# A change to a kernel

A Trainium2 kernel in raw Bass. Each change is traced through the code before it is run; then its result is given, and at the end why.

## The inputs

The reference program's inputs, by name, type and shape:

~~~text
L0_attn_z: float32 [4, 512, 128]
L0_attn_Wqkv: float32 [128, 384]
L0_attn_Wout: float32 [128, 128]
L0_ffn_centroids: float32 [8, 128]
L0_ffn_Wp: float32 [128, 128]
L0_ffn_bp: float32 [128]
L0_ffn_W1: float32 [8, 128, 512]
L0_ffn_b1: float32 [8, 512]
L0_ffn_W2: float32 [8, 512, 128]
L0_ffn_b2: float32 [8, 128]
L1_attn_Wq: float32 [128, 128]
L1_attn_bq: float32 [128]
L1_attn_Wk: float32 [128, 8]
L1_attn_bk: float32 [8]
L1_attn_Wv: float32 [128, 8]
L1_attn_bv: float32 [8]
L1_attn_Wo: float32 [128, 128]
L1_attn_bo: float32 [128]
L1_ffn_w_gate: float32 [352, 128]
L1_ffn_w_up: float32 [352, 128]
L1_ffn_w_down: float32 [128, 352]
~~~

## The kernel

This version passes the check below. Parts that the changes do not touch are left out, as marked.

~~~python
from contextlib import ExitStack
import concourse.bass as bass
import numpy as np
from concourse import mybir
F32 = mybir.dt.float32
BF16 = mybir.dt.bfloat16
F32R = mybir.dt.float32r
I32 = mybir.dt.int32
ALU = mybir.AluOpType
ACT = mybir.ActivationFunctionType
AX = mybir.AxisListType
P = 128
B, T, D = 4, 512, 128
NB = T // P
NT = B * NB
H, DK = 16, 8
HG = 4
G = H // HG
VW = 32
E, F, FC = 8, 512, 4
HALVES = 2
TH = NT // HALVES
NTL = 2 * TH + E - 1
XG, YB = 4, 3
I = 352
BLK = 16
TERMS = 6
SR = TERMS * DK
MR = SR
KR = P
SCALE = float(DK) ** -0.5
NEG = -1e30
EPS_LN = 1e-5
MAX_NORM, EPS_BALL, CLIP = 0.95, 1e-7, 0.99
S_BANK = (0, 2)
ST_BANK = (4, 5)
O_BANK = 6
M_BANK = 7
S_UNITS = [(3, (0, 1)), (3, (2, 3)), (2, (0, 1)), (2, (2, 3)), (1, (0, 1, 2, 3)), (0, (0, 1, 2, 3))]
NS = len(S_UNITS)
KB_AT = {0: (0, 512), 1: (512, 384), 3: (896, 128), 2: (1024, 256)}
PW = 1280
NV = 2 * HG + HG // 2
ALONE = 2 * NS
def warm(layer, s, g):
    return s == 0 and (layer == 0 or g >= 2)
# ... lines 47 to 72 left out
            def scores(*units):
                return [(n, s, g, u) for u in units for n in ("S",) + ("WARM",) * warm(layer, s, g) if s < B]
            def turned_scores(*units):
                return [("ST", s - 1, g, u) for u in units if 1 <= s <= B]
            def between(v):
                return [(n, b, k, 0) for n, b, k in misc[v] if 0 <= b < B]
# ... lines 79 to 88 left out
ROUTING = ["LN", "NORM", "XT", "XH", "SQ", "DOT", "R0", "R1", "RA", "RB", "R2", "R3", "R4", "CNT", "RANK", "POS"]
def routing_order(b):
    return [(n, b, 0, 0) for n in ROUTING]
def pairs(name, b, n, tile=0):
    return (name, b, n, tile)
def experts_order():
    rounds = []
    last = HALVES * NTL
    for k in range(-2, last + 1):
# ... lines 98 to 102 left out
        if 0 <= k + 1 < last:
            o.append(("H", k + 1, 0, 0))
        if 0 <= k < last:
            o.append(("HT", k, 0, 0))
        if k >= 1:
            o.append(("Y", k - 1, 0, 0))
        n = k + 2 + XG
        late = [NTL + 2 * (n - NTL - 2), NTL + 2 * (n - NTL - 2) + 1] if NTL + 2 <= n < NTL + 4 else []
        if n < last and not NTL <= n < NTL + XG:
            late = [n]
        o += [("XG", m, 0, 0) for m in late]
        rounds.append(o)
    return rounds
LONE = 6
def fp4_order():
    pairs = NB // 2
    def hidden(m):
        b, t = m // pairs, 2 * (m % pairs)
        if 2 * m < LONE:
            return [("GU", b, t, 0), ("HH", b, t, 0), ("GU", b, t + 1, 0), ("HH", b, t + 1, 0)], []
        return [("GU", b, t, 0), ("GU", b, t + 1, 0)], [("HH", b, t, 0), ("HH", b, t + 1, 0)]
    def rest(m):
        b, k = m // pairs, m % pairs
        return [("HT", b, 2 * k, 0), ("HT", b, 2 * k + 1, 0), ("DN", b, k, 0)]
    o = [("XT", 0, 0, 0), ("LN", 1, 0, 0)] + hidden(0)[0]
    for m in range(B * pairs):
        b, k = m // pairs, m % pairs
        if k == pairs - 1 and b + 1 < B:
            o.append(("XT", b + 1, 0, 0))
            if b and b + 2 < B:
                o.append(("LN", b + 2, 0, 0))
        made, read = hidden(m + 1) if m + 1 < B * pairs else ([], [])
        if k == 0 and b < 2:
            o += [(n, b + 1, 0, 0) for n in ("NORM", "QX")]
        o += made + [("QH", b, k, 0)]
        o += read
        if m > 1:
            o.append(("DA", (m - 2) // pairs, (m - 2) % pairs, 0))
        if m:
            o += rest(m - 1)
        if k == pairs - 1 and b + 2 < B:
            o += [(n, b + 2, 0, 0) for n in (("NORM", "QX") if b else ("LN",))]
    m = B * pairs - 1
    return o + rest(m) + [("DA", n // pairs, n % pairs, 0) for n in (m - 1, m)]
def merged(one, two):
    at = [((i + 0.5) / len(one), 0, i) for i in range(len(one))] + [((i + 0.5) / len(two), 1, i) for i in range(len(two))]
    return [(one, two)[w][i] for _, w, i in sorted(at)]
def network_order():
    def of(stage, steps):
        return [(stage, *step) for step in steps]
    def upto(steps, mark):
        at = steps.index(mark)
        return steps[:at], steps[at:]
    def setup(*names):
        return [("SETUP", n, 0, 0, 0) for n in names]
    (first0, steps0), (first1, steps1) = attention_order(0), attention_order(1)
    o = of("A0", first0[:1]) + setup("QKCOLS") + of("A0", first0[1:2]) + setup("CLEAR")
    before, after = upto(of("A0", first0[2:]), ("A0", "LN", 1, 0, 0))
    o += before + setup("ROWS", "COLS", "CENT", "CENTP", "CENTT", "CNORM") + after + setup("ONES", "LOAD")
    o += of("A0", steps0[0]) + setup("BROWS") + merged(of("A0", steps0[1]), [("SETUP", "LOADE", e, 0, 0) for e in range(E)])
    def flat(lists):
        return [step for r in lists for step in r]
    route = [of("M", routing_order(b)) for b in range(B)]
    scatter, gather = ([[("M", *pairs(n, b, m)) for m in range(2 * NB)] for b in range(B)] for n in ("SCAT", "GATH"))
    weights = [("SETUP", "WS", e, 0, 0) for e in range(E)]
    zeros = [("SETUP", "FILL", n, 0, 0) for n in range(HALVES * NTL)]
    first, rest = upto(of("A0", steps0[2]), ("A0", "WO", 0, 0, 0))
    o += merged(first, zeros[:NTL]) + rest[:1]
    last, rest3 = upto(of("A0", steps0[3]), ("A0", "S", 3, 3, 0))
# ... lines 172 to 179 left out
    def put(r, *steps):
        with_round[r] += of("M", steps)
# ... lines 182 to 220 left out
def network(nc, z, wqkv, wout, cent, wp, bp, w1, b1, w2, b2, wq, bq, wk, bk, wv, bv, wo, bo,
            wg, wu, wd, rope_q, rope_k, pick, out):
    ctx = ExitStack()
    with ctx:
        def sb(name, shape, dt=F32):
            return ctx.enter_context(nc.sbuf_tensor(name, shape, dt))
        def sem(name):
            return ctx.enter_context(nc.semaphore(name))
        ps = ctx.enter_context(nc.psum_tensor("ps", [P, 8, 512], F32))
# ... lines 230 to 238 left out
        ident = sb("ident", [P, P])
        identb = sb("identb", [P, P], BF16)
        fixed = sb("fixed", [P, 3])
# ... lines 242 to 299 left out
        earlier = sb("earlier", [P, P], BF16)
# ... lines 301 to 333 left out
        qs = sb("qs", [P, 3, 2, 48])
        w2f = w2_sb[:].rearrange("p e c n -> p (e c n)")
        gs = w2f[:, 0:2 * I].rearrange("p (s c) -> p s c", s=2)
        hh = w2f[:, 2 * I:6 * I].rearrange("p (s t c) -> p s t c", s=2, t=2)
        hq = w2f[:, 6 * I:(6 + NB) * I].rearrange("p (t c) -> p t c", t=NB)
        stf = stA_all[:].rearrange("p c h t -> p (c h t)").bitcast(F32)
        tmp_h = stf[:, 0:8 * I].rearrange("p (m s c) -> p m s c", m=2, s=2)
# ... lines 341 to 344 left out
        dst = nc.dram_tensor("stack_scratch", [B, 2, TERMS, D, T], BF16).ap()
        w1i = nc.dram_tensor("w1_scratch", [E, P, F], F32).ap()
        xs_d = [nc.dram_tensor(f"pairs_scratch{hf}", [NTL * P, D], F32).ap() for hf in range(HALVES)]
        ys_d = [nc.dram_tensor(f"outs_scratch{hf}", [NTL * P, D], F32).ap() for hf in range(HALVES)]
        dmx = nc.dram_tensor("max_scratch", [B, G, 3, HG, T], BF16).ap()
# ... lines 350 to 358 left out
        M = {n: sem(n + "_m") for n in "xsplit wsplit wupper xnT xh xhT sq dot roots r_a r_b cnt rank rkd pos xtt h ge ht hT y yb acc".split()}
        R = {n: sem(n + "_r") for n in "xs xq hb xnT gu si hh hq ht hqT dn done".split()}
# ... lines 361 to 367 left out
        dve_seq = sem("dve_seq")
# ... lines 369 to 371 left out
        def link(eng, ins):
            which, s = ("dve", dve_seq) if eng is nc.vector else ("pool", pool_seq)
            cnt[which] += 1
            ins.then_inc(s, 1)
            eng.wait_ge(s, cnt[which])
        N = {n: sem(n) for n in ("stat", "norm", "rstd", "xt")}
        both = ("xnT q k v qhi khi qrest krest qmid kmid split vraw va store "
                "sc maxd mt negm mpart st ex pv oTs ot on ont onTs wo xdone").split()
        rotary = "qs ks qf kf qsum ksum kacc kparts rotq rotk bias".split()
        A = []
# ... lines 382 to 384 left out
        def stored(layer, i):
            return mstore[i % 2], 16 * (layer * B * G // 2 + i // 2 + 1)
        loads = {n: [sem(f"{n}{g}") for g in range(G)] for n in ("loadA", "loadB", "mload")}
        STORES = (6, 3)
        NLA = (2, 1)
        def loaded(layer, b):
            return 16 * (NLA[0] * B * layer + NLA[layer] * (b + 1))
        def attention_sync(sp, layer, name, b, g, u):
# ... lines 393 to 400 left out
            elif name == "SPLITK":
                if layer == 0:
                    sp.wait_ge(a["split"], 2 * b + 2)
                    for g0, g1, w in ((0, 3, 0), (3, 5, 1), (5, 6, 2)):
                        sp.dma_start(dst[b, 1, g0:g1].rearrange("g p t -> p g t"),
                                     part[:, 1, w:w + 1, :].broadcast_to([P, g1 - g0, T])).then_inc(a["store"], 16)
            elif name in ("LOADA", "LOADB"):
                st, ld, used, per = (stA, "loadA", "sc", NS) if name == "LOADA" else (stB, "loadB", "st", NV)
# ... lines 409 to 428 left out
        def score_pair(layer, n):
            return S_BANK[0 if layer and n <= ALONE else n % 2]
        def attention_tensor(pe, take, layer, name, b, g, u):
            a = A[layer]
            i = b * G + g
            if name == "S":
# ... lines 435 to 450 left out
                for m, j in enumerate(heads):
# ... lines 452 to 455 left out
                    if m % per == per - 1:
                        diagonal = ps[:, bank, 0:per * w].rearrange("p (h k) -> p h k", k=w)[:, :, w - P:w]
                        last = pe.matmul(diagonal, identb[:], mask_qk[:].unsqueeze(1).broadcast_to([P, per, P]),
                                         start=False, stop=True)
                last.then_inc(a["sc"], 1)
            elif name == "ST":
                n = i * NV + u
# ... lines 463 to 469 left out
                if n >= 2:
                    pe.wait_ge(a["ex"], n - 1)
                bank = ps[:, ST_BANK[n % 2], :]
                todo = ([(u // 2, 0, 0)], [(u // 2, 1, 0), (u // 2, 3, 384)])[u % 2] if u < 2 * HG else [
# ... lines 474 to 487 left out
            elif name == "PV":
                pe.wait_ge(a["ex"], (i + 1) * NV)
                if i == 0 and layer == 0:
                    pe.wait_ge(made, MADE)
# ... lines 492 to 508 left out
            elif name == "XT":
                pe.wait_ge(N["norm"], 2 * B * layer + b + 1)
                take(a["xnT"], b + 1)
                for t in range(NB):
                    last = pe.transpose(misc[:, t * P:(t + 1) * P], xn[:, t, :], ident[:])
                last.then_inc(N["xt"], 1)
            elif name in ("Q", "QS", "K", "KS"):
                if b == 0 and layer == 0:
# ... lines 517 to 522 left out
                m = w.shape[1]
                pe.matmul(misc[0:m, :], w[:], xnT[:], start=True, stop=True).then_inc(a[name.lower()], 1)
            elif name == "V":
                take(a["vraw"], b + 1)
# ... lines 527 to 550 left out
        def powers(g, u):
            if u >= 2 * HG:
                j = 2 * (u - 2 * HG)
                return pT[:, g % 2, j:j + 2, 1024:PW]
            return pT[:, g % 2, u // 2, u % 2 * 512:(u % 2 + 1) * 512]
        def diagonal_blocks(row, u):
            if u >= 2 * HG:
                return row.rearrange("p (h c) -> p h c", h=2)[:, :, 0:P]
            return row.rearrange("p (a c) -> p a c", a=NB)[:, 0:(1, NB)[u % 2]:3, :]
        def attention_scalar(act, layer, name, b, g, u):
            a = A[layer]
            i = b * G + g
            if name == "ST":
# ... lines 564 to 572 left out
                if u >= 2 * HG:
                    src = src.rearrange("p (h c) -> p h c", h=2)
                act.activation(dst_, src, ACT.Exp, scale=SCALE).then_inc(a["ex"], 1)
            elif name == "MT":
                act.wait_ge(a["mt"], i + 1)
                if i >= 2:
                    act.wait_ge(*stored(layer, i - 2))
                elif layer:
                    act.wait_ge(*stored(0, B * G - 2 + i))
                act.activation(mrow[32 * (g % 2):32 * (g % 2) + 3 * HG, :], misc[0:3 * HG, :], ACT.Copy).then_inc(a["negm"], 1)
            elif name == "XT":
                act.wait_ge(N["xt"], 2 * B * layer + b + 1)
                if b:
                    act.wait_ge(a["v"], b)
                act.activation(xnT[:], misc[:], ACT.Copy).then_inc(a["xnT"], 1)
            elif name in ("Q", "K") and layer == 0:
                act.wait_ge(a[name.lower()], b + 1)
                if b:
                    act.wait_ge(a["store"], 16 * STORES[0] * b)
                act.activation(part[:, "QK".index(name), 0, :], misc[:], ACT.Copy).then_inc(a[name.lower() + "hi"], 1)
            elif name in ("QH", "KH"):
                c, m = "QK".index(name[0]), (P, SR)[name == "KH"]
# ... lines 595 to 599 left out
                elif layer:
                    act.wait_ge(A[0]["store"], 16 * STORES[0] * B)
                act.activation(part[0:m, c, 0, :], q32[0:m, 2 * c, :], ACT.Copy).then_inc(a[name[0].lower() + "hi"], 1)
            elif name in ("QM", "KM"):
                c, m = "QK".index(name[0]), (P, SR)[layer and name == "KM"]
                act.wait_ge(a[name[0].lower() + "rest"], b + 1)
                act.activation(part[0:m, c, 1, :], rest_of(layer, c)[0:m], ACT.Copy).then_inc(a[name[0].lower() + "mid"], 1)
            elif name == "V" and layer == 0:
                act.wait_ge(a["v"], b + 1)
                if b >= 2:
                    act.wait_ge(a["va"], b - 1)
                act.activation(vraw[:, b % 2].rearrange("p n d -> p (n d)"), misc[:], ACT.Copy).then_inc(a["vraw"], 1)
            elif name == "PV":
                act.wait_ge(a["pv"], i + 1)
                if i:
                    act.wait_ge(a["ot"], i)
                act.activation(oT[:], ps[:, O_BANK, :], ACT.Copy).then_inc(a["oTs"], 1)
            elif name == "ONT":
                act.wait_ge(a["ont"], b + 1)
                if b:
                    act.wait_ge(a["wo"], b)
                act.activation(onT, misc[:], ACT.Copy).then_inc(a["onTs"], 1)
        def rest_of(layer, c):
            return q32[:, (c, 2 * c + 1)[layer], :]
        def attention_vector(dve, layer, name, b, g, u):
# ... lines 625 to 633 left out
            elif name == "QS":
                dve.wait_ge(a["qs"], b + 1)
                nc.vector.scalar_tensor_tensor(rot[:, 1, :], misc, cols[:, 2:3], rq[:, 1, :], ALU.add,
                                               ALU.mult).then_inc(a["rotq"], 1)
# ... lines 638 to 655 left out
            elif name == "V" and layer:
# ... lines 657 to 659 left out
                nc.vector.tensor_tensor(vraw1[:, b % 2], misc[:, 0:NB * DK].rearrange("p (t c) -> p t c", t=NB),
                                        bvb[:].unsqueeze(1).broadcast_to([P, NB, DK]), ALU.add).then_inc(a["vraw"], 1)
                dve.wait_ge(a["kparts"], b + 1)
                link(nc.vector, nc.vector.tensor_scalar(kA[0:SR, b, :], part[0:SR, 1, 0, :], pick_sb[:, 0:1], None, ALU.mult))
# ... lines 664 to 667 left out
            elif name == "S":
                qb, heads = S_UNITS[u]
                n = i * NS + u
                if u == 0 and i >= 2:
                    dve.wait_ge(a["mpart"], i - 1)
                dve.wait_ge(a["sc"], n + 1)
                w = (qb + 1) * P
                nh = len(heads)
# ... lines 676 to 680 left out
                else:
                    src = ps[:, pair, :].rearrange("p (h k) -> p h k", k=w)
                nc.vector.tensor_reduce(mx[:, g % 2, qb, heads[0]:heads[0] + nh], src, AX.X, ALU.max).then_inc(a["maxd"], 1)
            elif name == "MP":
                dve.wait_ge(a["maxd"], (i + 1) * NS)
# ... lines 686 to 711 left out
        def attention_gpsimd(pool, layer, name, b, g, u):
# ... lines 713 to 736 left out
            elif name == "VA":
# ... lines 738 to 740 left out
                if layer:
                    pool.wait_ge(N["norm"], 2 * B * layer + b + 1)
                    xs = x[:, b * NB:(b + 1) * NB, :]
                    nc.gpsimd.tensor_tensor(xs, xs, bob[:].unsqueeze(1).broadcast_to([P, NB, D]), ALU.add).then_inc(a["bias"], 1)
                if layer == 0:
                    nc.gpsimd.tensor_copy(vA[:, :, :, 0:DK], vraw[:, b % 2].rearrange("p n (h c) -> p n h c", h=H)).then_inc(a["va"], 1)
                else:
                    nc.gpsimd.tensor_copy(vA[:, :, 0, 0:DK], vraw1[:, b % 2]).then_inc(a["va"], 1)
        def setup_sync(sp, name, c):
            if name == "LOAD":
                sp.wait_ge(cleared, 3)
                sp.dma_start(stB[MR:MR + 3, 1], fill[:].unsqueeze(1).broadcast_to([3, 2 * HG, T])).then_inc(ld_fill, 16)
            elif name == "FILL":
                if c == 0:
                    sp.wait_ge(cleared, 4)
                    sp.wait_ge(ld_fill, 16)
                sp.dma_start(xs_d[c // NTL][c % NTL * P:(c % NTL + 1) * P, :].rearrange("(p n) d -> p n d", p=P // 2),
                             b1r[P // 2:P, 0:D].bitcast(F32).unsqueeze(1).broadcast_to([P // 2, 2, D])).then_inc(ld_fill, 16)
            elif name == "LOADE":
                if c == 0:
# ... lines 761 to 764 left out
            elif name == "LOADX":
                sp.wait_ge(ld_e, 32)
                sp.wait_ge(scat, 16 * 2 * TH)
                sp.wait_ge(N["xt"], B + 2)
                for e in range(E - 2, E):
                    sp.dma_start(w2_sb[:, e], w2[e].rearrange("(c p) n -> p c n", p=P)).then_inc(ld_e, 16)
# ... lines 771 to 776 left out
        def setup_tensor(pe, take, name, c):
            bank = setup["su_bank"]
            if name == "COLS":
# ... lines 780 to 782 left out
                for k, (row, n) in enumerate(((0, P), (2, P), (3, P), (5, SR), (6, SR))):
                    last = pe.matmul(misc[0:n, k:k + 1], rows[0:1, row, 0:n], ones[0:1, 0:1], start=True, stop=True)
                last.then_inc(bank, 1)
            elif name == "CENTT":
                take(setup["su_took"], 2)
                pe.wait_ge(setup["su_cent"], 4)
                pe.transpose(misc[:, 0:E], csq[:], ident[0:E, 0:E]).then_inc(bank, 1)
            elif name == "CNORM":
                take(setup["su_took"], 3)
                pe.matmul(misc[:, 0:E], ones[:], cpT2[:], start=True, stop=True).then_inc(bank, 1)
            elif name == "TW":
                pe.wait_ge(setup["su_wq"], c + 1)
                take(setup["su_took"], 4 + c)
                for r in range(3):
                    m = min(P, I - r * P)
                    if c < 2:
                        last = pe.transpose(misc[:, r * P:r * P + m], w_in[0:m, c, r, :], ident[0:m, 0:m])
                    else:
                        last = pe.transpose(misc[0:m, r * P:(r + 1) * P], w_dn[:, r * P:r * P + m], ident[:])
                last.then_inc(bank, 1)
        def block_scales(v, n, sc, inv):
            link(nc.vector, nc.vector.tensor_reduce(sc, v.rearrange("p (k c) -> p k c", c=BLK), AX.X, ALU.max,
                                                    apply_absolute_value=True))
            tiny, below_one = (fixed[:, k:k + 1].broadcast_to(sc.shape) for k in range(2))
            link(nc.vector, nc.vector.scalar_tensor_tensor(sc, sc, 1.0 / 6.0, tiny, ALU.mult, ALU.max))
            link(nc.vector, nc.vector.reciprocal(inv, sc))
            return nc.vector.tensor_tensor(inv, inv, below_one, ALU.mult)
        def binades(v, n, inv, tmp):
            y, m = (tmp[:, k, 0:n] for k in range(2))
            link(nc.vector, nc.vector.tensor_tensor(y.rearrange("p (k c) -> p k c", c=BLK), v.rearrange("p (k c) -> p k c", c=BLK),
                                                    inv.unsqueeze(2).broadcast_to([P, n // BLK, BLK]), ALU.mult))
            link(nc.vector, nc.vector.tensor_scalar(m.bitcast(I32), y.bitcast(I32), 0x7F800000, None, ALU.bitwise_and))
            return nc.vector.tensor_scalar(m, m, 1.0, 1.5 * 2.0 ** 22, ALU.max, ALU.mult)
        def on_grid(eng, n, tmp):
            y, m = (tmp[:, k, 0:n] for k in range(2))
            link(eng, eng.tensor_tensor(y, y, m, ALU.add))
            return eng.tensor_tensor(y, y, m, ALU.subtract)
        def scaled(eng, n, out_, sc, tmp):
            return eng.tensor_tensor(out_.rearrange("p (k c) -> p k c", c=BLK),
                                     tmp[:, 0, 0:n].rearrange("p (k c) -> p k c", c=BLK),
                                     sc.unsqueeze(2).broadcast_to([P, n // BLK, BLK]), ALU.mult)
        def setup_vector(dve, name, c):
            v, took, bank = nc.vector, setup["su_took"], setup["su_bank"]
            if name == "CLEAR":
                v.memset(stA[:, 1].rearrange("p h t -> p (h t)"), 0.0).then_inc(cleared, 1)
            elif name == "QKCOLS":
                dve.wait_ge(ld_w0, 32)
                for n, w in ((0, wqp[0]), (1, wkp)):
                    v.tensor_copy(w[:].rearrange("p (d h) -> p d h", h=H),
                                  wqkv_sb[:, n * D:(n + 1) * D].rearrange("p (h d) -> p d h", h=H)).then_inc(made_w, 1)
            elif name == "ROWS":
                setup_rows_vector(dve)
            elif name == "COLS":
                dve.wait_ge(bank, 1)
                v.tensor_copy(cols[:, 0:3], misc[:, 0:3])
                v.tensor_copy(cols[0:SR, 3:5], misc[0:SR, 3:5]).then_inc(took, 1)
            elif name == "BROWS":
                dve.wait_ge(ld_b, 16 * 5)
                dve.wait_ge(made, MADE)
                dve.wait_ge(cleared, 3)
                link(v, v.tensor_scalar(row32i[:], row32i[:], 31, None, ALU.bitwise_and))
                link(v, v.tensor_copy(row32[:], row32i[:]))
# ... lines 845 to 850 left out
            elif name == "CENT":
                dve.wait_ge(ld_e, 16 * 2)
                link(v, v.tensor_tensor(csq[:], cent_sb[:], cent_sb[:], ALU.mult))
                link(v, v.reduce_sum(cs[:, 0:1], csq[:], AX.X))
                v.tensor_scalar(cs[:, 1:2], cs[:, 0:1], EPS_BALL ** 2, None, ALU.max).then_inc(setup["su_cent"], 1)
            elif name == "CENTP":
                dve.wait_ge(setup["su_cent"], 3)
# ... lines 858 to 876 left out
            elif name == "QV":
# ... lines 878 to 880 left out
                link(v, on_grid(v, m, tmp_w))
                scaled(v, m, w, sc, tmp_w).then_inc(setup["su_wq"], 1)
                dve.wait_ge(setup["su_wq"], c + 1)
            elif name == "TW":
# ... lines 885 to 890 left out
        def setup_rows_vector(dve):
# ... lines 892 to 909 left out
            v.tensor_copy(k6[:, :, 0:half_d], bk_[:, :, half_d:].broadcast_to([1, TERMS, half_d]))
            v.tensor_copy(k6[:, :, half_d:], bk_[:, :, 0:half_d].broadcast_to([1, TERMS, half_d])).then_inc(setup["su_cent"], 1)
        def setup_scalar(act, name, c):
            if name == "WS":
                if c == 0:
                    act.wait_ge(ld_we, 16 * (2 * E - 2))
                act.activation(w_hi[:, c, :], w_lo[:, c, :].bitcast(F32), ACT.Copy).then_inc(M["wupper"], 1)
        def setup_gpsimd(pool, name, c):
            if name == "WS":
# ... lines 919 to 923 left out
            elif name == "ONES":
# ... lines 925 to 928 left out
                nc.gpsimd.iota(order8[:], pattern=[[-1, E]], base=E, channel_multiplier=0,
                               allow_small_or_imprecise_dtypes=True).then_inc(made, 1)
                nc.gpsimd.memset(onesb[:], 1.0).then_inc(made, 1)
                link(nc.gpsimd, nc.gpsimd.memset(earlier[:], 1.0))
# ... lines 933 to 937 left out
                nc.gpsimd.iota(fulls[:], pattern=[[P, E]], base=0, channel_multiplier=0,
                               allow_small_or_imprecise_dtypes=True).then_inc(made, 1)
                nc.gpsimd.iota(slots[:], pattern=[[1, NTL]], base=0, channel_multiplier=0,
                               allow_small_or_imprecise_dtypes=True).then_inc(made, 1)
                nc.gpsimd.iota(row32i[:], pattern=[[0, 1]], base=0, channel_multiplier=1).then_inc(made, 1)
                pool.wait_ge(made, MADE)
# ... lines 944 to 947 left out
        def norm_vector(dve, n, name, b, ready, to=None):
# ... lines 949 to 959 left out
            else:
                dve.wait_ge(N["rstd"], n + 1)
                if n:
                    dve.wait_ge(N["xt"], n)
                for t in range(NB):
                    ins = nc.vector.scalar_tensor_tensor(xn[:, t, :] if to is None else to[:, t, :], xs[:, t, :], mv[:, t, 0:1],
                                                         rstd[:, t:t + 1].broadcast_to([P, D]), ALU.subtract, ALU.mult)
                ins.then_inc(N["norm"], 1)
        def norm_gpsimd(pool, n):
            pool.wait_ge(N["stat"], n + 1)
            link(nc.gpsimd, nc.gpsimd.tensor_scalar(veps[:], mv[:, :, 1], EPS_LN, None, ALU.add))
            nc.gpsimd.tensor_tensor(rstd[:], veps[:], half[:, 0:NB], ALU.pow).then_inc(N["rstd"], 1)
        def uses(hf, r, ring):
            return sum(1 for n in range((hf + 1) * NTL) if n % ring == r)
# ... lines 974 to 987 left out
        def experts_tensor(pe, take, name, b, e, f):
            n = b
            if name == "XT":
                pe.wait_ge(N["norm"], B + b + 1)
                take(M["xnT"], b + 1)
                for t in range(NB):
                    last = pe.transpose(misc[:, t * P:(t + 1) * P], xe[b // 2][:, b % 2 * NB + t, :], ident[:])
                last.then_inc(N["xt"], 1)
            elif name == "XH":
                pe.wait_ge(M["xnT"], b + 1)
                take(M["xhT"], b + 1)
                pe.matmul(misc, wp_sb[:], xmT, start=True, stop=True).then_inc(M["xh"], 1)
            elif name == "DOT":
                pe.wait_ge(M["sq"], b + 1)
# ... lines 1002 to 1007 left out
            elif name == "RANK":
# ... lines 1009 to 1014 left out
                pe.matmul(misc[:, NB * E:2 * NB * E], onesb[:], counted[:].rearrange("p t e -> p (t e)"),
                          start=True, stop=True).then_inc(M["rank"], 1)
            elif name == "REG":
                hf, k = n // NTL, n % NTL
# ... lines 1019 to 1021 left out
            elif name == "XTT":
# ... lines 1023 to 1025 left out
                else:
                    pe.wait_ge(A[0]["oTs"], B * G)
                pe.transpose(turned, xg[:, n % XG, :], ident[:]).then_inc(M["xtt"], 1)
            elif name == "H":
                hf, k = n // NTL, n % NTL
                pe.wait_ge(M["xsplit"], n + 1)
                if n == 0:
                    pe.wait_ge(M["wsplit"], E)
                    pe.wait_ge(A[0]["maxd"], B * G * NS)
                    pe.wait_ge(A[0]["ex"], B * G * NV)
                if n >= 2:
                    pe.wait_ge(M["ge"], n - 1)
# ... lines 1038 to 1042 left out
                pe.matmul(bank, x_lo[:, n % 2, :], whi, start=False, stop=False)
                pe.matmul(bank, hot[:, hf, k:k + 1].broadcast_to([P, P]), b1r[:], start=False, stop=True).then_inc(M["h"], 1)
            elif name == "HT":
                pe.wait_ge(M["ge"], n + 1)
# ... lines 1047 to 1051 left out
            elif name == "Y":
# ... lines 1053 to 1060 left out
                for c in range(FC):
                    pe.matmul(o, hT[:, n % 2, c * P:(c + 1) * P], w2e[:, bass.ds(tiles[n] + c * D, D)],
                              start=(c == 0), stop=False)
                pe.matmul(o, hot[:, hf, k:k + 1].broadcast_to([P, P]), b2r[:], start=False, stop=True).then_inc(M["y"], 1)
        turned, made_out = ps[:, O_BANK, 0:P], ps[:, ST_BANK[1], 0:P]
        def experts_scalar(act, name, b, e, f):
            n = b
            if name == "XT":
                act.wait_ge(N["xt"], B + b + 1)
                if b:
                    act.wait_ge(M["dot"], b)
                act.activation(xmT, misc, ACT.Copy).then_inc(M["xnT"], 1)
            elif name == "XH":
                act.wait_ge(M["xh"], b + 1)
# ... lines 1075 to 1079 left out
            elif name == "H":
                act.wait_ge(M["h"], n + 1)
                if n >= 2:
                    act.wait_ge(M["ht"], n - 1)
                act.activation(h_sb[:, n % 2, :], ps[:, S_BANK[1] + n % 2, :], ACT.Gelu).then_inc(M["ge"], 1)
            elif name == "HT":
                act.wait_ge(M["ht"], n + 1)
                if n >= 2:
                    act.wait_ge(M["y"], n - 1)
                act.activation(hT[:, n % 2, :], ps[:, ST_BANK[0], :], ACT.Copy).then_inc(M["hT"], 1)
            elif name == "Y":
                act.wait_ge(M["y"], n + 1)
                if n >= YB:
                    act.wait_ge(st_y[n % YB], 16 * (n // YB))
                act.activation(yb[:, n % YB, :], made_out, ACT.Copy).then_inc(M["yb"], 1)
        def experts_vector(dve, name, b, e, f):
            v = nc.vector
# ... lines 1097 to 1112 left out
            elif name == "RANK":
                dve.wait_ge(M["rank"], b + 1)
                link(v, v.tensor_copy(rank[:], misc[:, 0:NB * E].rearrange("p (t e) -> p t e", e=E)))
                v.tensor_reduce(e8[:, 2], misc[:, NB * E:2 * NB * E].rearrange("p (t e) -> p e t", e=E),
                                AX.X, ALU.add).then_inc(M["rkd"], 1)
            elif name == "POS":
                place_vector(dve, b)
# ... lines 1120 to 1142 left out
            def tokens(ap):
                return ap.unsqueeze(1).broadcast_to(tee)
            def before(out_, n):
                link(v, v.tensor_tensor(e88[:], lower8[:], n.unsqueeze(1).broadcast_to(eee), ALU.mult))
                link(v, v.tensor_reduce(out_, e88[:], AX.X, ALU.add))
            def tiles_of(out_):
                link(v, v.tensor_tensor(e88[:], count.unsqueeze(2).broadcast_to(eee), fulls[:].unsqueeze(1).broadcast_to(eee), ALU.is_gt))
                link(v, v.tensor_reduce(out_, e88[:], AX.X, ALU.add))
# ... lines 1151 to 1186 left out
        def route_vector(dve, b, part):
            v = nc.vector
            eight = [P, NB, E]
            def each(ap):
                return ap.unsqueeze(2).broadcast_to(eight)
            def same(ap):
                return ap.unsqueeze(1).broadcast_to(eight)
# ... lines 1194 to 1197 left out
            if part == "0":
                v.tensor_scalar(ss, rt[:, :, E], EPS_BALL ** 2, None, ALU.max).then_inc(M["r_b"], 1)
            elif part == "1":
                dve.wait_ge(M["roots"], 2 * b + 1)
# ... lines 1202 to 1232 left out
            elif part == "4":
# ... lines 1234 to 1236 left out
                link(v, v.reciprocal(w_, s_))
                link(v, v.tensor_tensor(two[:, 1], two[:, 0], w_.unsqueeze(2).broadcast_to([P, NB, 2]), ALU.mult))
                for k in range(2):
                    link(v, v.tensor_copy(share[:, k, b * NB:(b + 1) * NB], two[:, 1, :, 1 - k]))
# ... lines 1241 to 1251 left out
                pool.wait_ge(M["r_b"], 2 * b + 2)
                g_.tensor_tensor(two[:, 3], two[:, 2], phalf[:].rearrange("p (t k) -> p t k", t=NB), ALU.pow).then_inc(M["roots"], 1)
            elif name in ("SCAT", "GATH"):
                t, k = e // 2, e % 2
                hf, row = b // 2, b % 2 * NB + t
                if f:
                    pool.wait_ge(M["xtt"], f)
                at = bass.IndirectOffsetOnAxis(ap=pos_i[:, b, k, t:t + 1], axis=0)
                if name == "SCAT":
                    if e == 0:
                        pool.wait_ge(M["pos"], b + 1)
                        pool.wait_ge(ld_fill, 16 * (1 + HALVES * NTL))
                    g_.indirect_dma_start(xs_d[hf], at, xe[hf][:, row, :], None).then_inc(scat, 16)
                else:
                    if e == 0 and b % 2 == 0:
                        for r in range(YB):
                            pool.wait_ge(st_y[r], 16 * uses(hf, r, YB))
                        if hf:
                            pool.wait_ge(M["y"], HALVES * NTL)
                            pool.wait_ge(M["acc"], TH)
                        else:
                            pool.wait_ge(A[0]["wo"], B)
                            pool.wait_ge(scat, 16 * 2 * NT)
                    g_.indirect_dma_start(yg[hf][k][:, row, :], None, ys_d[hf], at).then_inc(ld_yg[b % 2], 16)
        def gu_bank(n):
            return 0 if n <= LONE else 2 * (n % 2)
        def turn_bank(n):
            return ps[:, O_BANK, :] if n % 2 and n > LONE - 4 else misc
        def down_at(m):
            if m < LONE // 2 - 2:
                return ps[:, 0:2, I:I + P]
            return ps[:, ST_BANK[m % 2], 0:2 * P].rearrange("p (k c) -> p k c", k=2)
        def fp4_tensor(pe, take, name, b, t, u):
            n = b * NB + t
            if name == "XT":
                pe.wait_ge(R["xq"], b + 1)
                take(R["xnT"], b + 1)
                for k in range(NB):
                    last = pe.transpose(misc[:, k * P:(k + 1) * P], xn[:, k, :], ident[:])
                last.then_inc(N["xt"], 1)
            elif name == "GU":
                if t == 0:
                    pe.wait_ge(R["xnT"], b + 1)
                if n == 0:
                    pe.wait_ge(A[1]["maxd"], B * G * NS)
                elif n < LONE:
                    pe.wait_ge(R["hh"], n)
                elif n == LONE:
                    pe.wait_ge(R["hh"], n)
                    pe.wait_ge(A[1]["ex"], B * G * NV)
                else:
                    pe.wait_ge(R["hh"], n - 1)
                if n == LONE + 2:
                    pe.wait_ge(R["done"], LONE // 2 - 2)
                for c in range(2):
                    last = pe.matmul(ps[:, gu_bank(n) + c, 0:I], xqT[:, b % 2, t * P:(t + 1) * P], wguT[:, c, :],
                                     start=True, stop=True)
                last.then_inc(R["gu"], 1)
            elif name == "HT":
                pe.wait_ge(R["hq"], n // 2 + 1)
                if turn_bank(n) is misc:
                    take(R["hqT"], n + 1)
                elif n >= LONE - 1:
                    pe.wait_ge(R["hqT"], n - 1)
                else:
                    pe.wait_ge(A[1]["oTs"], B * G)
                for r in range(3):
                    m = min(P, I - r * P)
                    last = pe.transpose(turn_bank(n)[0:m, r * P:(r + 1) * P], hq[:, t, r * P:r * P + m], ident[:])
                last.then_inc(R["ht"], 1)
            elif name == "DN":
                m = b * (NB // 2) + t
                if m < LONE // 2 - 2:
                    pe.wait_ge(R["hh"], 2 * m + 6)
                if m > 1:
                    pe.wait_ge(R["done"], m - 1)
                for k in range(2):
                    pe.wait_ge(R["hqT"], 2 * m + k + 1)
                    for r in range(3):
                        w = min(P, I - r * P)
                        last = pe.matmul(down_at(m)[:, k, :], hqT[0:w, k, r, :], wdT[0:w, r, :],
                                         start=(r == 0), stop=(r == 2))
                last.then_inc(R["dn"], 1)
        def fp4_scalar(act, name, b, t, u):
            n = b * NB + t
            if name == "XT":
                act.wait_ge(N["xt"], 3 * B + b + 1)
                if b >= 2:
                    act.wait_ge(R["gu"], (b - 1) * NB)
                if b == 0:
                    act.wait_ge(A[1]["store"], 16 * STORES[1] * B)
                    act.wait_ge(A[1]["kacc"], B)
                act.activation(xqT[:, b % 2, :], misc, ACT.Copy).then_inc(R["xnT"], 1)
            elif name == "GU":
                act.wait_ge(R["gu"], n + 1)
                if n >= 2:
                    act.wait_ge(R["hh"], n - 1)
                if n < LONE:
                    act.activation(gs[:, n % 2, :], ps[:, gu_bank(n), 0:I], ACT.Tanh, scale=0.5).then_inc(R["si"], 1)
                else:
                    act.activation(gs[:, n % 2, :], ps[:, gu_bank(n), 0:I], ACT.Silu).then_inc(R["si"], 1)
            elif name == "HT":
                act.wait_ge(R["ht"], n + 1)
                if n >= 2:
                    act.wait_ge(R["dn"], n // 2)
                elif n == 0:
                    act.wait_ge(A[1]["va"], B)
                bank = turn_bank(n)
                act.activation(hqT[:, n % 2, 0:2, :].rearrange("p r c -> p (r c)"), bank[:, 0:2 * P], ACT.Copy)
                act.activation(hqT[0:I - 2 * P, n % 2, 2, :], bank[0:I - 2 * P, 2 * P:3 * P], ACT.Copy).then_inc(R["hqT"], 1)
        def fp4_vector(dve, name, b, t, u):
            v = nc.vector
            n = b * NB + t
            if name in ("LN", "NORM"):
                norm_vector(dve, 3 * B + b, name, b, (A[1]["xdone"], b + 1))
            elif name == "QX":
                dve.wait_ge(N["norm"], 3 * B + b + 1)
                if b:
                    dve.wait_ge(R["xq"], b)
                sc, inv = (qs[:, 0, k, 0:T // BLK] for k in range(2))
                xf = xn[:].rearrange("p t d -> p (t d)")
                link(v, block_scales(xf, T, sc, inv))
                binades(xf, T, inv, tmp_x).then_inc(R["xs"], 1)
            elif name == "HH":
                dve.wait_ge(R["si"], n + 1)
                if n >= 4:
                    dve.wait_ge(R["hb"], n // 2 - 1)
                h, g, up = hh[:, (n // 2) % 2, n % 2, :], gs[:, n % 2, :], ps[:, gu_bank(n) + 1, 0:I]
                if n < LONE:
                    link(v, v.scalar_tensor_tensor(h, g, 1.0, ps[:, gu_bank(n), 0:I], ALU.add, ALU.mult))
                    v.scalar_tensor_tensor(h, h, 0.5, up, ALU.mult, ALU.mult).then_inc(R["hh"], 1)
                else:
                    v.tensor_tensor(h, up, g, ALU.mult).then_inc(R["hh"], 1)
            elif name == "QH":
                m = b * 2 + t
                dve.wait_ge(R["hh"], 2 * m + 2)
                if m >= 2:
                    dve.wait_ge(R["hq"], m - 1)
                hv = hh[:, m % 2].rearrange("p t c -> p (t c)")
                sc, inv = (qs[:, 1 + m % 2, k, 0:2 * I // BLK] for k in range(2))
                link(v, block_scales(hv, 2 * I, sc, inv))
                binades(hv, 2 * I, inv, tmp_h[:, m % 2]).then_inc(R["hb"], 1)
            elif name == "DA":
                m = b * 2 + t
                dve.wait_ge(R["dn"], m + 1)
                xt = x[:, 2 * m:2 * m + 2, :]
                v.tensor_tensor(xt, down_at(m), xt, ALU.add).then_inc(R["done"], 1)
        def fp4_gpsimd(pool, name, b, t, u):
            if name == "LN":
                norm_gpsimd(pool, 3 * B + b)
            elif name == "QH":
                m = b * 2 + t
                pool.wait_ge(R["hb"], m + 1)
                if b:
                    pool.wait_ge(R["ht"], (b - 1) * NB + 2 * t + 2)
                link(nc.gpsimd, on_grid(nc.gpsimd, 2 * I, tmp_h[:, m % 2]))
                scaled(nc.gpsimd, 2 * I, hq[:, 2 * t:2 * t + 2, :].rearrange("p t c -> p (t c)"),
                       qs[:, 1 + m % 2, 0, 0:2 * I // BLK], tmp_h[:, m % 2]).then_inc(R["hq"], 1)
            elif name == "QX":
                pool.wait_ge(R["xs"], b + 1)
                link(nc.gpsimd, on_grid(nc.gpsimd, T, tmp_x))
                scaled(nc.gpsimd, T, xn[:].rearrange("p t d -> p (t d)"), qs[:, 0, 0, 0:T // BLK], tmp_x).then_inc(R["xq"], 1)
                pool.wait_ge(R["xq"], b + 1)
        order = network_order()
        block = ctx.enter_context(nc.Block())
        @block.sync
        def _(sp):
            xv = z.rearrange("b (n p) d -> p b n d", p=P)
            sp.dma_start(x[:, 0:NB, :], xv[:, 0]).then_inc(ld_x[0], 16)
            sp.dma_start(wqkv_sb[:], wqkv).then_inc(ld_w0, 16)
            sp.dma_start(wo_sb[0][:], wout).then_inc(ld_w0, 16)
            for b in range(1, B):
                sp.dma_start(x[:, b * NB:(b + 1) * NB, :], xv[:, b]).then_inc(ld_x[b], 16)
            sp.dma_start(wq1[:], wq).then_inc(ld_w1, 16)
            sp.dma_start(wkv1[:, 0, :], wk).then_inc(ld_w1, 16)
            sp.dma_start(wkv1[:, 1, :], wv).then_inc(ld_w1, 16)
            sp.dma_start(wo_sb[1][:], wo).then_inc(ld_w1, 16)
# ... lines 1429 to 1450 left out
            for b in range(B):
                sp.wait_ge(R["done"], (b + 1) * (NB // 2))
                sp.dma_start(ov[:, b], x[:, b * NB:(b + 1) * NB, :]).then_inc(out_done, 16)
            sp.wait_ge(out_done, 16 * B)
# ... lines 1455 to 1460 left out
            def take(s, value):
                if free[0]:
                    pe.wait_ge(*free[0])
                free[0] = (s, value)
# ... lines 1465 to 1474 left out
        def _(act):
            for stage, *step in order:
                if stage in ("A0", "A1"):
                    attention_scalar(act, int(stage[1]), *step)
                elif stage == "SETUP":
                    setup_scalar(act, *step[:2])
                elif stage == "M":
                    experts_scalar(act, *step)
                elif stage == "F":
                    fp4_scalar(act, *step)
# ... lines 1485 to 1500 left out
        def _(pool):
            link(nc.gpsimd, nc.gpsimd.memset(ident[:], 0.0))
            link(nc.gpsimd, nc.gpsimd.affine_select(ident[:], ident[:], compare_op=ALU.not_equal, fill=1.0, base=0,
                                                    pattern=[[-1, P]], channel_multiplier=1))
            nc.gpsimd.tensor_copy(identb[:], ident[:]).then_inc(made, 1)
            for m, step, mul in ((mask_qk, -1, 1), (mask_kq, 1, -1)):
                link(nc.gpsimd, nc.gpsimd.memset(m[:], 0.0))
# ... lines 1508 to 1522 left out
MADE = 16
_INS = ["L0_attn_z", "L0_attn_Wqkv", "L0_attn_Wout", "L0_ffn_centroids", "L0_ffn_Wp", "L0_ffn_bp", "L0_ffn_W1",
        "L0_ffn_b1", "L0_ffn_W2", "L0_ffn_b2", "L1_attn_Wq", "L1_attn_bq", "L1_attn_Wk", "L1_attn_bk", "L1_attn_Wv",
        "L1_attn_bv", "L1_attn_Wo", "L1_attn_bo", "L1_ffn_w_gate", "L1_ffn_w_up", "L1_ffn_w_down"]
def shape_constants():
    pos = np.arange(T, dtype=np.float32)
    freqs = (np.float32(1.0) / np.float32(10000.0) ** (np.arange(0, DK, 2, dtype=np.float32) / np.float32(DK)))
    ang = pos[None, :] * freqs.astype(np.float32)[:, None]
    s, c = np.sin(ang), np.cos(ang)
    cc, ss = np.concatenate([c, -c]), np.concatenate([s, s])
    rope_q = np.stack([np.repeat(cc, H, 0), np.repeat(ss, H, 0)]).astype(np.float32)
    rope_k = np.stack([np.tile(cc, (TERMS, 1)), np.tile(ss, (TERMS, 1))]).astype(np.float32)
    pick = np.zeros((SR, 3), np.float32)
    for term, p in enumerate((0, 0, 0, 1, 1, 2)):
        pick[term * DK:(term + 1) * DK, p] = 1.0
    return {"rope_q": rope_q, "rope_k": rope_k, "pick": pick}
def kernel(**inputs):
# ... lines 1540 to 1545 left out
    for name, a in given:
        arrays[f"in_{name}_dram"] = a
        args.append(nc.dram_tensor(f"in_{name}_dram", a.shape, _mybir.dt.from_np(a.dtype), kind="ExternalInput").ap())
    args.append(nc.dram_tensor("out_0_dram", (B, T, D), F32, kind="ExternalOutput").ap())
# ... lines 1550 to 1553 left out
~~~

## The check

Each version is built for the chip and then run in the instruction-level simulator with its race detector on. The run must end, and the outputs must be finite and agree with the reference within bounds. A version can fail by a data race, a semaphore race, a deadlock, NaN or inf, wrong values, a read of memory that it has not written, or a refusal by the build. The simulator fills memory that was never written with NaN and refuses most reads of bytes that still belong to an earlier tile. The race detector takes semaphore waits and drains, with what follows from them, as order. Queue order serves between TensorE's matmuls and transposes, except in the row-tile case below; on another engine it does not order a compute instruction's write after an earlier compute instruction's read, whatever the distance. It also counts as data races, when nothing orders them, two engines on one PSUM bank and 32-partition quadrant, reads included; two matmuls from different row tiles of one tiling mode into one bank and quadrant; and two Pool instructions in which different Q7 cores both read or both write the same 16 partitions, the cores being counted from each operand's start partition. A wait on an engine's compute instruction covers its earlier compute instructions. Most reads of SBUF or PSUM bytes last written under another tensor's name are refused, padding included.

## Change 1, to the kernel above

~~~diff
--- before.py
+++ after.py
@@ -811,6 +811,8 @@
             y, m = (tmp[:, k, 0:n] for k in range(2))
             link(nc.vector, nc.vector.tensor_tensor(y.rearrange("p (k c) -> p k c", c=BLK), v.rearrange("p (k c) -> p k c", c=BLK),
                                                     inv.unsqueeze(2).broadcast_to([P, n // BLK, BLK]), ALU.mult))
+            return powers_of_two(y, m)
+        def powers_of_two(y, m):
             link(nc.vector, nc.vector.tensor_scalar(m.bitcast(I32), y.bitcast(I32), 0x7F800000, None, ALU.bitwise_and))
             return nc.vector.tensor_scalar(m, m, 1.0, 1.5 * 2.0 ** 22, ALU.max, ALU.mult)
         def on_grid(eng, n, tmp):
@@ -1330,7 +1332,8 @@
                     for r in range(3):
                         w = min(P, I - r * P)
                         last = pe.matmul(down_at(m)[:, k, :], hqT[0:w, k, r, :], wdT[0:w, r, :],
-                                         start=(r == 0), stop=(r == 2))
+                                         start=(r == 0), stop=False)
+                    last = pe.matmul(down_at(m)[:, k, :], ident[:], x[:, 2 * m + k, :], start=False, stop=True)
                 last.then_inc(R["dn"], 1)
         def fp4_scalar(act, name, b, t, u):
             n = b * NB + t
@@ -1359,6 +1362,10 @@
                 bank = turn_bank(n)
                 act.activation(hqT[:, n % 2, 0:2, :].rearrange("p r c -> p (r c)"), bank[:, 0:2 * P], ACT.Copy)
                 act.activation(hqT[0:I - 2 * P, n % 2, 2, :], bank[0:I - 2 * P, 2 * P:3 * P], ACT.Copy).then_inc(R["hqT"], 1)
+            elif name == "DA":
+                m = b * 2 + t
+                act.wait_ge(R["dn"], m + 1)
+                act.activation(x[:, 2 * m:2 * m + 2, :], down_at(m), ACT.Copy).then_inc(R["done"], 1)
         def fp4_vector(dve, name, b, t, u):
             v = nc.vector
             n = b * NB + t
@@ -1388,14 +1395,16 @@
                 if m >= 2:
                     dve.wait_ge(R["hq"], m - 1)
                 hv = hh[:, m % 2].rearrange("p t c -> p (t c)")
-                sc, inv = (qs[:, 1 + m % 2, k, 0:2 * I // BLK] for k in range(2))
-                link(v, block_scales(hv, 2 * I, sc, inv))
-                binades(hv, 2 * I, inv, tmp_h[:, m % 2]).then_inc(R["hb"], 1)
-            elif name == "DA":
-                m = b * 2 + t
-                dve.wait_ge(R["dn"], m + 1)
-                xt = x[:, 2 * m:2 * m + 2, :]
-                v.tensor_tensor(xt, down_at(m), xt, ALU.add).then_inc(R["done"], 1)
+                n_ = 2 * I // BLK
+                sc = qs[:, 1 + m % 2, 0, 0:n_]
+                top, inv = (ps[:, S_BANK[1] + m % 2, I + k * n_:I + (k + 1) * n_] for k in range(2))
+                link(v, v.tensor_reduce(top, hv.rearrange("p (k c) -> p k c", c=BLK), AX.X, ALU.max, apply_absolute_value=True))
+                link(v, v.scalar_tensor_tensor(sc, top, 1.0 / 6.0, fixed[:, 0:1].broadcast_to(sc.shape), ALU.mult, ALU.max))
+                link(v, v.reciprocal(inv, sc))
+                y, e_ = (tmp_h[:, m % 2, k, :] for k in range(2))
+                link(v, v.scalar_tensor_tensor(y.rearrange("p (k c) -> p k c", c=BLK), hv.rearrange("p (k c) -> p k c", c=BLK), 1.0 - 2.0 ** -24,
+                                               inv.unsqueeze(2).broadcast_to([P, n_, BLK]), ALU.mult, ALU.mult))
+                powers_of_two(y, e_).then_inc(R["hb"], 1)
         def fp4_gpsimd(pool, name, b, t, u):
             if name == "LN":
                 norm_gpsimd(pool, 3 * B + b)
~~~

### Trace

1. Hunks in order.
- `binades` now ends in a new helper `powers_of_two(y, m)`, holding the same two DVE instructions.
- DN: the last of the `r` matmuls loses `stop`. One matmul per `k` is added, `ident` by `x[:, 2 * m + k, :]`, into `down_at(m)[:, k, :]`.
- `fp4_scalar` gains "DA": it waits `R["dn"]`, copies `down_at(m)` into `x[:, 2m:2m+2]` and increments `R["done"]`.
- `fp4_vector` loses DA with its `dn` wait. Its QH keeps `top` and `inv` in PSUM bank `S_BANK[1] + m % 2`, columns 352 to 439, while `sc` stays in `qs` and `y`, `e_` stay in `tmp_h`.

2. Helper. Does the split change QX? `binades` links the product, then returns `powers_of_two(y, m)`, whose first instruction is linked and whose last is returned for `then_inc`. The instructions and links are the same. The name is bound before any call runs, because the order is walked after all the definitions. Closed.

3. DN values. `down_at(0)` is `ps[:, 0:2, I:I + P]`: k=0 in bank 0 and k=1 in bank 1, columns 352..479. For m=1, both k share bank 5, columns 0..127 and 128..255. Does the start of k=1 spoil k=0? Per k, the code issues r=0 with start, then r=1, r=2 and the identity with `start=False`, so k=0 is complete before k=1 clears the bits of bank 5. The Trainium skill's page on PSUM says that only bits are cleared, not data. The residual is therefore added to a live sum, and `ident` is 128x128 fp32 with `x[:, j, :]` as 128x128 fp32. Values hold.

4. Does PE read finished `x`? The norm for batch b waits `(A[1]["xdone"], b + 1)`, Pool's `xq` follows that norm, and PE's XT waits `R["xq"], b + 1` before the GU and DN of that batch. The write of `x` in DA waits `dn >= m + 1`, after the identity matmuls. `out` waits `R["done"], (b + 1) * (NB // 2)`. That chain closes for `x` itself.

5. Operands in QH. `tensor_reduce` writes fp32 to PSUM. The next instruction takes `top` from PSUM and `fixed` from SBUF. `reciprocal` writes PSUM from SBUF. The last product takes `hv` from SBUF and `inv` from PSUM, so there is at most one PSUM tensor input each time. n_ = 704 / 16 = 44, so columns run 352..395 and 396..439, inside 512. `tmp_h[:, m % 2, k, :]` is 8*352/4 = 704 wide, matching `hv`. Each dependent DVE pair is linked, and `hb` is incremented by the last. `1.0 - 2.0 ** -24` is applied before `inv` instead of after, which moves only roundings. Legal.

6. Who else uses banks 2 and 3 while QH does? `gu_bank(n)` is 0 for n <= 6, else `2 * (n % 2)`, so n=7 uses banks 2 and 3, n=8 banks 0 and 1, and n=9 banks 2 and 3 again.
- m=0: QH(0) uses bank 2. Around it GU(2), GU(3) are in banks 0 and 1, so there is no GU conflict.
- m=1: QH(1) uses bank 3; GU(4), GU(5) are in banks 0 and 1.
- m=2: `fp4_order` calls `hidden(3)`. 2*3 < LONE is false, so `made` = GU(6), GU(7) and `read` = HH(6), HH(7). The list is GU(6), GU(7), QH(2), HH(6), HH(7).

7. Is GU(7) ordered with QH(2)? On PE, n=7 takes the else branch, `pe.wait_ge(R["hh"], n - 1)`, that is hh >= 6. t is 3, so there is no `xnT` wait, and n is not 8, so there is no `done` wait. It writes `ps[:, 2, 0:352]` and `ps[:, 3, 0:352]`. On DVE, QH(2) waits `R["hh"], 6` and `R["hq"], 1`, then writes and reads `ps[:, 2, 352:440]`. Both sides are released by HH(5).
- Does QH(2) follow GU(7) by some other path? In `fp4_order`, DVE's steps just before it are NORM and QX for b=2. NORM there waits `N["xt"]` up to the XT of b=1, which PE issues before GU(4). `hq` >= 1 comes from QH(0). Neither passes GU(7). DVE first learns of a later GU through HH(6)'s `si` wait, after QH(2).
- Does GU(7) follow QH(2)? GU(6) asks for hh >= 6 and `A[1]["ex"]`. PE's previous steps HT(0), HT(1) and DN(0) ask for hq >= 1, hqT and hh >= 6. None asks for hb >= 3 or hq >= 3.
So TensorE and VectorE are unordered on bank 2, in all four quadrants. Disjoint columns do not help: the Trainium skill's PSUM page states that a different address in the same bank and quadrant still collides.

8. A middle trip and the last. m=3: GU(9) waits hh >= 8 and writes banks 2 and 3, while QH(3) starts after hh = 8 in bank 3. m=6: GU(15) waits hh >= 14, and QH(6) starts at hh = 14 in bank 2. m=7 makes no further GU. The conflict recurs from m=2 to m=6. ACT's Silu of n=7 reads bank 2 after gu >= 8 and hh >= 6, which QH(2) does not gate either.

9. DA on ACT. DA(0) is listed after HH(6), HH(7). ACT reaches it after its GU(6) and GU(7) (gu >= 8, hh >= 6), with dn >= 1, and reads banks 0 and 1. DVE's HH(6) reads `up` from `gu_bank(6) + 1` = bank 1 after si >= 7. ACT's DA(0) does not ask for hh >= 7, and HH(6) does not ask for `done`. When DA sat on DVE, both reads were on one engine. Now they are two engines on bank 1, a second unordered pair, reads against reads. GU(8) still waits done >= 1, so PE's overwrite is safe.

10. Deadlock. DN(m) asks for done >= m - 1, given by ACT's DA(m-2), which is listed before DN(m-1) and needs dn >= m - 1 only. ACT's HT(n) asks for dn >= n // 2, from an earlier DN. No cycle appears.

11. Left-out lines of `attention_tensor` place some turned scores, so whether QH(0) or QH(1) meets them in banks 2 and 3 stays open and is not needed.

12. Weighing. Values, operands and waits for `x` hold. The QH(2) scratch in bank 2 against GU(7) is unordered on every schedule and repeats. DA(0) against HH(6) on bank 1 is a second fault of the same kind. The forecast is a data race by PSUM bank conflict.

Verdict before the run: it fails with a data race (chance of passing: 3 in 100).

### Result

The version failed with a data race.

~~~text
PsumBankConflict: PSUM bank conflict (core 0): DVE WRITE(ps) and the earlier PE WRITE(ps) both use PSUM bank 2, partitions 0-31, and nothing orders them: the earlier instruction is PE instruction #3457 and engine DVE is only synchronized with PE instructions through #3454.
Prior Instruction I-7210 :  PE Matmult wait:S[hh_r]>=6 out=[dt.float32@ps_set+1024:[[4096, 128], [1, 352]]] in=[dt.float32@wguT_set:[[704, 128], [1, 352]], dt.float32@part_set+896:[[1536, 128], [1, 128]]] start_tensor_calc=True stop_tensor_calc=True tile_size=(128, 128) tile_position=(0, 0) 
Current Instruction I-11176 : DVE TensorReduce wait:S[hq_r]>=1 out=[dt.float32@ps_set+1376:[[4096, 128], [1, 44]]] in=[dt.float32@w2_sb_set+704:[[4096, 128], [16, 44], [1, 16]]] op=AluOpType.max axis=AxisListType.X apply_absolute_value=True  update:S[dve_seq]++1
~~~

## Trying a fix

Step 7: `S[hh_r]>=6` at `ps_set+1024` is GU(7); `S[hq_r]>=1` at `ps_set+1376`, column 352 of bank 2, is the reduce of QH(2). Every bank has an owner, so `top` and `inv` need SBUF `qs`. Step 9's DA(0) needs HH(6), `hh >= 7`.

~~~diff
--- before.py
+++ after.py
@@ -1366,4 +1366,6 @@
                 m = b * 2 + t
                 act.wait_ge(R["dn"], m + 1)
+                if m < LONE // 2 - 2:
+                    act.wait_ge(R["hh"], LONE + 1)
                 act.activation(x[:, 2 * m:2 * m + 2, :], down_at(m), ACT.Copy).then_inc(R["done"], 1)
         def fp4_vector(dve, name, b, t, u):
@@ -1397,8 +1399,7 @@
                 hv = hh[:, m % 2].rearrange("p t c -> p (t c)")
                 n_ = 2 * I // BLK
-                sc = qs[:, 1 + m % 2, 0, 0:n_]
-                top, inv = (ps[:, S_BANK[1] + m % 2, I + k * n_:I + (k + 1) * n_] for k in range(2))
-                link(v, v.tensor_reduce(top, hv.rearrange("p (k c) -> p k c", c=BLK), AX.X, ALU.max, apply_absolute_value=True))
-                link(v, v.scalar_tensor_tensor(sc, top, 1.0 / 6.0, fixed[:, 0:1].broadcast_to(sc.shape), ALU.mult, ALU.max))
+                sc, inv = (qs[:, 1 + m % 2, k, 0:n_] for k in range(2))
+                link(v, v.tensor_reduce(sc, hv.rearrange("p (k c) -> p k c", c=BLK), AX.X, ALU.max, apply_absolute_value=True))
+                link(v, v.scalar_tensor_tensor(sc, sc, 1.0 / 6.0, fixed[:, 0:1].broadcast_to(sc.shape), ALU.mult, ALU.max))
                 link(v, v.reciprocal(inv, sc))
                 y, e_ = (tmp_h[:, m % 2, k, :] for k in range(2))
~~~

QH no longer touches PSUM; its 44 columns fit the 48 of `qs`, and `hq >= m - 1` guards slot reuse. DA(0) follows HH(6), which needs only `si >= 7` from an earlier ACT step, so no cycle forms; HH(8) follows through `done >= 1` and GU(8). The residual matmul, the moved copy and the earlier scaling stay. The remaining risks are rounding and an order in left-out lines that leaned on DA's old place on DVE. A pass is likely. Chance of passing: 86 in 100.

The patched version passed the check.

The pass confirms that the patched waits and `qs` slots satisfy the check; it does not test step 9's pair alone or settle a chip. The patch cures the fault and gives up only the PSUM scratch. "need SBUF" is too strong: ordered PSUM scratch could also serve. "needs only `si >= 7`" is false: HH(6) also has `dve.wait_ge(R["hb"], n // 2 - 1)`, here 2, and follows QH(2) on DVE; still no cycle.

## Why change 1 failed

Accesses of two engines to one PSUM bank and 32-partition quadrant must be ordered, disjoint columns included: the check and the Trainium skill's PSUM page both say so. Before the change QH's scales lay in `qs`, in SBUF, and DA shared DVE with HH. A chip would be exposed too: by that page it does not arbitrate, overlapping accesses raise `PSUM_COLLISION`, and the colliding VectorE write is mostly dropped. No chip run is shown.

The trace in hindsight. The forecast was right. Step 7 decided it and names the message's pair with both waits. Step 11 has "turned scores" perhaps in "banks 2 and 3", but the printed line is `bank = ps[:, ST_BANK[n % 2], :]`, banks 4 and 5. Steps 6 and 8 do not examine one pair: QH(1) in bank 3 follows HH(5), so GU(7)'s wait for hh 6 alone does not cover it. Whether another wait orders the two rests on left-out lines of `network_order` and of the attention steps. No run reported the pair, and the patched version removes it with the PSUM scratch. Step 9's second fault, DA(0) against HH(6) on bank 1, was not reached by the failing run. The patched version orders that pair by the wait for hh 7.

To carry over. When a change moves a VectorE scratch from SBUF into spare columns of a PSUM bank, list every matmul into that bank and find a wait between each and the scratch. Two instructions released by the same semaphore value are not ordered by it.
